# A change to a kernel

A Trainium2 kernel in Tile. Each change is traced through the code before it is run; then its result is given, and at the end why.

## The inputs

From the reference program:

~~~python
kernel_name = 'mk_seq_postln_d1_jaxref_r4_00c25b'
~~~

The reference program's inputs, by name, type and shape:

~~~text
L0_attn_hidden_states: float32 [8, 1024, 256]
L0_attn_Wq: float32 [256, 256]
L0_attn_bq: float32 [256]
L0_attn_Wk: float32 [256, 256]
L0_attn_bk: float32 [256]
L0_attn_Wv: float32 [256, 256]
L0_attn_bv: float32 [256]
L0_attn_Wo: float32 [256, 256]
L0_attn_bo: float32 [256]
L0_attn_gru_const: float32 [1, 16, 1, 1]
L0_attn_gru_W: float32 [8, 16]
L0_attn_gru_b: float32 [8]
L0_attn_rel_embed: float32 [80, 16]
L0_ffn_Wr: float32 [8, 256]
L0_ffn_W1: float32 [8, 256, 1024]
L0_ffn_b1: float32 [8, 1024]
L0_ffn_W2: float32 [8, 1024, 256]
L0_ffn_b2: float32 [8, 256]
L0_ffn_fw1: float32 [256, 1024]
L0_ffn_fb1: float32 [1024]
L0_ffn_fw2: float32 [1024, 256]
L0_ffn_fb2: float32 [256]
~~~

## The kernel

This version passes the check below. Parts that the changes do not touch are left out, as marked.

~~~python
import math
from contextlib import ExitStack
import numpy as np
import concourse.bass as bass
import concourse.tile as tile
from concourse import mybir
from concourse.masks import make_identity
from concourse._compat import with_exitstack
F32 = mybir.dt.float32
BF16 = mybir.dt.bfloat16
I32 = mybir.dt.int32
F32R = mybir.dt.float32r
# ... lines 13 to 15 left out
PSUM = bass.MemoryType.PSUM
DRAM = bass.MemoryType.DRAM
P = 128
H, D = 16, 16
NG, HG = 4, 4
E = H * D
# ... lines 22 to 24 left out
CH = 512
REACH = 192
NEAR = 2
EDGE = (NEAR + 1) * P - 1
STRIP = 2 * EDGE + 2
WIN = P + 2 * REACH
HALF = P // 2
# ... lines 32 to 35 left out
HP = 2
# ... lines 37 to 43 left out
FULL, GRAN = 3, 256
# ... lines 45 to 83 left out
):
    nc = tc.nc
    B, N, _ = x.shape
    T = B * N
    NI = N // P
    NCH = N // CH
    IPC = CH // P
    NK = E // P
    NF = FF // P
    CAP = capacity(T)
    assert CAP % P == 0 and N % CH == 0
# ... lines 95 to 97 left out
    keep = ctx.enter_context(tc.tile_pool(name="keep", bufs=1))
    dram = ctx.enter_context(tc.tile_pool(name="dram", bufs=1, space=DRAM))
    xd = dram.tile([ROWS, E + META], F32, name="xd")
    yd = dram.tile([FB0 + 1, E], F32, name="yd")
    ident = keep.tile([P, P], F32, name="ident")
    make_identity(nc, ident)
# ... lines 104 to 107 left out
    def layernorm(ypool, ys, outs, tag):
# ... lines 109 to 115 left out
        nc.vector.tensor_scalar(rstd, mv[:, :, 1], EPS, None, ALU.add)
        rs = ypool.tile([P, n], F32, tag=f"rs{tag}", name="rs")
        nc.gpsimd.tensor_tensor(rs, rstd, neghalf[:, :n], ALU.pow)
        for t, (y, o) in enumerate(zip(ys, outs)):
            nc.vector.tensor_scalar(
                o, y, mv[:, t, 0:1], rs[:, t : t + 1], ALU.subtract, ALU.mult
            )
    with ExitStack() as at:
        cst = at.enter_context(tc.tile_pool(name="cst", bufs=1))
        perb = at.enter_context(tc.tile_pool(name="perb", bufs=2))
        once = at.enter_context(tc.tile_pool(name="once", bufs=1))
        work = at.enter_context(tc.tile_pool(name="work", bufs=2))
        rt = at.enter_context(tc.tile_pool(name="rt", bufs=1))
        ps_s = at.enter_context(tc.tile_pool(name="ps_s", bufs=2, space=PSUM))
        ps_m = at.enter_context(tc.tile_pool(name="ps_m", bufs=1, space=PSUM))
        ps_x = at.enter_context(tc.tile_pool(name="ps_x", bufs=1, space=PSUM))
        ps_o = at.enter_context(tc.tile_pool(name="ps_o", bufs=1, space=PSUM))
# ... lines 133 to 148 stand in the diff
                    "(t p) e -> p t e", p=P
                ),
# ... lines 151 to 156 stand in the diff
        nc.sync.dma_start(
            out=gb_ld.rearrange("p g o -> p (g o)"), in_=gru_b.to_broadcast([P, 8])
        )
        gw_ld = cst.tile([P, 2, 4], F32, name="gw_ld")
        nc.sync.dma_start(out=gw_ld.rearrange("p g o -> p (g o)"), in_=gru_w)
        gc_sb = cst.tile([P, H], F32, name="gc_sb")
        nc.sync.dma_start(out=gc_sb, in_=gru_c.to_broadcast([P, H]))
        wq_sb = cst.tile([P, NK, E], F32, name="wq_sb")
        wk_sb = cst.tile([P, NK, E], F32, name="wk_sb")
        bq_sb = cst.tile([P, NK], F32, name="bq_sb")
        bk_sb = cst.tile([P, NK], F32, name="bk_sb")
        for sb, src in ((wk_sb, wk), (wq_sb, wq)):
            for k in range(NK):
                nc.scalar.dma_start(
                    out=sb[:, k, :].rearrange("p (h d) -> p h d", d=D),
                    in_=src[k * P : (k + 1) * P, :].rearrange("p (h w) -> p h w", w=32)[
                        :, :, :D
                    ],
                )
        for h in range(H):
            k, r = divmod(h * D, P)
            nc.scalar.dma_start(
                out=bk_sb[r : r + D, k : k + 1],
                in_=kcl[8:9, h * 32 : h * 32 + D].rearrange("o d -> d o"),
            )
            nc.scalar.dma_start(
                out=bq_sb[r : r + D, k : k + 1],
                in_=bq[(h % HG) * 32 : (h % HG) * 32 + D, h // HG : h // HG + 1],
            )
        wv_sb = cst.tile([P, NK, E], F32, name="wv_sb")
        wr_sb = cst.tile([P, NK, NE], F32, name="wr_sb")
        wo_sb = cst.tile([P, NK, E], F32, name="wo_sb")
        bo_sb = cst.tile([P, E], F32, name="bo_sb")
        bv_sb = cst.tile([P, E], F32, name="bv_sb")
        def later_weights():
            for sb, src in ((wv_sb, wv), (wr_sb, wr)):
                nc.sync.dma_start(out=sb, in_=src.rearrange("(k p) m -> p k m", p=P))
            nc.sync.dma_start(out=bv_sb, in_=bv.to_broadcast([P, E]))
            nc.sync.dma_start(out=bo_sb, in_=wo[D : D + 1, :].to_broadcast([P, E]))
            for h in range(H):
                k, r = divmod(h * D, P)
                nc.sync.dma_start(
                    out=wo_sb[r : r + D, k, :], in_=wo[h * 32 : h * 32 + D, :]
                )
        scale = 1.0 / math.sqrt(D)
        nc.vector.tensor_scalar(wq_sb, wq_sb, scale, None, ALU.mult)
        nc.vector.tensor_scalar(bq_sb, bq_sb, scale, None, ALU.mult)
        gs = cst.tile([P, 2], F32, name="gs")
        nc.vector.tensor_reduce(gs, gw_ld, AX.X, ALU.add)
        gb = cst.tile([P, 2], F32, name="gb")
        nc.vector.tensor_reduce(gb, gb_ld, AX.X, ALU.add)
        wg = cst.tile([P, NK, H, 2], F32, name="wg")
        nc.vector.tensor_copy(
            wg.rearrange("p k h g -> p (k h) g"),
            gs.unsqueeze(1).to_broadcast([P, NK * H, 2]),
        )
        for base, sign in ((0, 1), (D - 1, -1)):
            nc.gpsimd.affine_select(
                out=wg, in_=wg, compare_op=ALU.is_ge, fill=0.0, base=base,
                pattern=[[sign * P, NK], [-sign * D, H], [0, 2]], channel_multiplier=sign,
            )
        anti = cst.tile([P, P], F32, name="anti")
        nc.gpsimd.memset(anti, 0.0)
        nc.gpsimd.affine_select(
            out=anti, in_=anti, compare_op=ALU.not_equal, fill=1.0, base=-(P - 1),
# ... lines 222 to 253 left out
        strip = work.tile([H, STRIP], F32, tag="bias", name="strip")
        buckets = bucket_of(np.arange(STRIP) - EDGE)
        cuts = [0, *(np.flatnonzero(np.diff(buckets)) + 1), STRIP]
        for lo, hi in zip(cuts[:-1], cuts[1:]):
# ... lines 258 to 262 left out
        back = work.tile([H, STRIP], F32, tag="bias", name="back")
        for lo, hi in zip(cuts[:-1], cuts[1:]):
# ... lines 265 to 289 left out
        farb = cst.tile([P, 2, H], F32, name="farb")
        for side, bk in enumerate((int(farn[0]), int(far[0]))):
# ... lines 292 to 296 left out
        gd = [dram.tile([H, N], F32, name=f"gd{i}") for i in range(2)]
        qd = [dram.tile([3, E, N], BF16, name=f"qd{i}") for i in range(2)]
        kd = [dram.tile([3, E, N], BF16, name=f"kd{i}") for i in range(2)]
        dd = [dram.tile([3, E, N // 2], BF16, name=f"dd{i}") for i in range(2)]
        fd = [dram.tile([3, NI, H, N], BF16, name=f"fd{i}") for i in range(2)]
# ... lines 302 to 311 left out
        QS = [cst.tile([R_ALL, HP, N], BF16, name=f"qs{i}") for i in range(3)]
        KS = [cst.tile([R_ALL, HP, N], BF16, name=f"ks{i}") for i in range(3)]
        KD = [cst.tile([R_SHIFT, HP, N // 2], BF16, name=f"ks_d{i}") for i in range(2)]
# ... lines 315 to 333 left out
        def clearing():
            for rows in (xd[:, :], yd[1:, :]):
                per, width = rows.shape[0] // P, rows.shape[1]
                spread = rows.rearrange("(p n) e -> p n e", p=P)
                for lo in range(0, per, 4):
                    n = min(4, per - lo)
                    nc.sync.dma_start(
                        out=spread[:, lo : lo + n, :],
                        in_=zero[:, :, :width].to_broadcast([P, n, width]),
                    )
                    for _ in range(4):
                        yield
            nc.sync.dma_start(out=yd[0:1, :], in_=zero[0:1, 0, :E])
        def first_part(n, parts, rest):
            after(n, lambda: nc.scalar.copy(parts[:, 0, :], rest))
            after(n + 1, lambda: nc.gpsimd.tensor_tensor(
                rest, rest, parts[:, 0, :], ALU.subtract
            ))
        def second_part(n, parts, rest):
            after(n, lambda: nc.scalar.copy(parts[:, 1, :], rest))
            after(n + 1, lambda: nc.gpsimd.tensor_tensor(
                parts[:, 2, :], rest, parts[:, 1, :], ALU.subtract
            ))
        class Batch:
            pass
        def first_parts(parts, rest):
            nc.scalar.copy(parts[:, 0, :], rest)
            nc.gpsimd.tensor_tensor(rest, rest, parts[:, 0, :], ALU.subtract)
        def last_parts(parts, rest):
            nc.scalar.copy(parts[:, 1, :], rest)
            nc.gpsimd.tensor_tensor(parts[:, 2, :], rest, parts[:, 1, :], ALU.subtract)
        BANK, HELD, SLOW, FREE, ODD = range(5)
        waiting = []
        def after(n, what):
            waiting.append([n, what])
# ... lines 369 to 372 left out
                waiting.remove(w)
                w[1]()
        def prologue(b, pieces):
            me = batches[b]
            xT = once.tile([P, NK, N], F32, tag="xT", name=f"xT{b}")
            for n in range(NI // 2):
                yield BANK
                pt = bank("pt")
                ptv = pt.rearrange("p (k t n) -> p k t n", k=NK, t=2)
                for k in range(NK):
                    for t in range(2):
                        nc.tensor.transpose(
                            ptv[:, k, t, :], pieces[n][:, t, k * P : (k + 1) * P], ident
                        )
                yield HELD
                nc.scalar.copy(
# ... lines 389 to 539 stand in the diff
            for j in range(0, NI, 2):
                yield BANK
                pv = bank("pv")
                pvv = pv.rearrange("p (j e) -> p j e", j=2)
                for jj in range(2):
                    for k in range(NK):
                        nc.tensor.matmul(
                            pvv[:, jj, :],
                            xT[:, k, (j + jj) * P : (j + jj + 1) * P],
                            wv_sb[:, k, :],
                            start=(k == 0),
                            stop=(k == NK - 1),
                        )
                yield SLOW
                for jj in range(2):
                    nc.vector.tensor_tensor(
                        v[:, j + jj, :, 0:D],
                        pvv[:, jj, :].rearrange("p (h d) -> p h d", h=H),
# ... lines 558 to 564 stand in the diff
                xt[:, t : t + 2, :E], xt[:, t : t + 2, :E],
                bo_sb.unsqueeze(1).to_broadcast([P, 2, E]), ALU.add,
            )
        def epilogue(b, me):
            xt, oD = me.xt, me.oD
            for t in range(0, NI, 2):
                yield BANK
                po = bank("po")
                pov = po.rearrange("p (t e) -> p t e", t=2)
                for tt in range(2):
                    for k in range(NK):
                        nc.tensor.matmul(
                            pov[:, tt, :],
                            oD[:, k, (t + tt) * P : (t + tt + 1) * P],
                            wo_sb[:, k, :],
                            start=(k == 0),
                            stop=(k == NK - 1),
                        )
                yield SLOW
                nc.vector.tensor_tensor(
                    xt[:, t : t + 2, :E], xt[:, t : t + 2, :E], pov, ALU.add
                )
            mv = rt.tile([P, NI, 2], F32, tag="mva", name="mva")
            for t in range(NI):
                if t % 2 == 0:
                    yield FREE
                st = rt.tile([P, 6], F32, tag="sta", name="sta", bufs=2)
                nc.vector.bn_stats(st, xt[:, t, :E])
                nc.vector.bn_aggr(mv[:, t, :], st)
            yield FREE
            rs = rt.tile([P, NI], F32, tag="rsa", name="rsa")
            nc.gpsimd.tensor_tensor(rs, mv[:, :, 1], eps_c, ALU.add)
            nc.gpsimd.tensor_tensor(rs, rs, neghalf, ALU.pow)
            off = rt.tile([P, NI], F32, tag="offa", name="offa")
            nc.gpsimd.tensor_tensor(off, mv[:, :, 0], rs, ALU.mult)
            nc.gpsimd.tensor_tensor(off, zero[:, 0, :NI], off, ALU.subtract)
            yield FREE
            for t in range(NI):
                if t % 2 == 0:
                    yield FREE
                nc.scalar.activation(
                    xt[:, t, :E], xt[:, t, :E], AF.Identity,
                    bias=off[:, t : t + 1], scale=rs[:, t : t + 1],
                )
            lg = rt.tile([P, NI, NE], F32, tag="lg", name="lg")
            for t in range(0, NI, 2):
                yield BANK
                px = bank("px")
                pxv = px.rearrange("p (t k n) -> p t k n", t=2, k=NK)
                for tt in range(2):
                    for k in range(NK):
                        nc.tensor.transpose(
                            pxv[:, tt, k, :], xt[:, t + tt, k * P : (k + 1) * P], ident
                        )
                yield HELD
                x1T = rt.tile([P, 2, NK, P], F32, tag="x1T", name="x1T")
                nc.scalar.copy(x1T.rearrange("p t k n -> p (t k n)"), px)
                yield BANK
                pl = bank("pl")[:, : 2 * NE].rearrange("p (t e) -> p t e", t=2)
                for tt in range(2):
                    for k in range(NK):
                        nc.tensor.matmul(
                            pl[:, tt, :], x1T[:, tt, k, :], wr_sb[:, k, :],
                            start=(k == 0), stop=(k == NK - 1),
                        )
                yield HELD
                nc.scalar.copy(lg[:, t : t + 2, :], pl)
            def small(tag, *shape):
                return rt.tile([P, *shape], F32, tag=tag, name=f"{tag}{b}")
            def over_e(a):
                return a.unsqueeze(2).to_broadcast([P, NI, NE])
            mult, add, sub = (
# ... lines 637 to 703 left out
            for e in range(NE):
                yield FREE
                if e:
                    sub(stay, stay, spill)
                mult(who, match[:, e, :], stay)
                running(e)
                yield BANK
                pc = count(e)
                yield SLOW
                nc.vector.tensor_scalar(
                    place[:, :, e], pc, float(e * CAP - 1), None, ALU.add
                )
                nc.vector.scalar_tensor_tensor(
                    spill, pc, float(CAP), who, ALU.is_gt, ALU.mult
# ... lines 718 to 720 left out
            yield FREE
# ... lines 722 to 725 left out
            yield BANK
            pc = count(NE)
            yield SLOW
            nc.vector.tensor_scalar(fbrow, pc, float(FB0 - 1), None, ALU.add)
            if b == B - 1:
                yield BANK
                pf = bank("pf")[:, : NE + 1]
                nc.tensor.matmul(pf, ones, now[:, :, NI - 1], start=True, stop=True)
                yield SLOW
                nc.vector.tensor_copy(counts, pf)
            ts = slice(b * NI, (b + 1) * NI)
            ss = [small(f"s{k}", NI) for k in range(TOP_K)]
            yield FREE
            for k in range(TOP_K):
                mult(oh[k], oh[k], place)
                mult(top[k], top[k], both)
                mult(xt[:, :, M_W + k], top[k], stay)
            add(xt[:, :, M_W], xt[:, :, M_W], fell)
            yield FREE
            for k in range(TOP_K):
                nc.vector.tensor_reduce(ss[k], oh[k], AX.X, ALU.add)
            yield FREE
            for k, s in enumerate(ss):
                diff = small(f"diff{k}", NI)
                sub(diff, fbrow, s)
                mult(diff, diff, fell)
                add(s, s, diff)
                nc.gpsimd.tensor_copy(slot_i[k][:, ts], s)
                add(xt[:, :, M_PL + k], s, ones[:, :NI])
            nc.gpsimd.tensor_scalar(
                xt[:, :, M_TOK], number, 1.0, float(b * N), ALU.mult, ALU.add
            )
            streams.start(scatters(b, xt))
        def scatters(b, xt):
            for t in range(NI):
                col = b * NI + t
                for k in range(TOP_K):
                    yield ODD
                    nc.gpsimd.indirect_dma_start(
                        out=xd[:, :],
                        out_offset=bass.IndirectOffsetOnAxis(
                            ap=slot_i[k][:, col : col + 1], axis=0
                        ),
                        in_=xt[:, t, :],
                        in_offset=None,
                    )
        batches = [Batch() for _ in range(B)]
# ... lines 773 to 779 stand in the diff
                    out=QS[u % 3][R_FAR:R_SHIFT],
                    in_=fd[b % 2][:, :, hp * HP : (hp + 1) * HP, :].rearrange(
                        "a j h n -> (a j) h n"
                    ),
                )
            src, dst = ((kd, KS[u % 3]), (dd, KD[u % 2]), (qd, QS[u % 3]))[which]
            for r, parts in enumerate(PRODUCTS):
                nc.sync.dma_start(
                    out=dst[r * D : (r + 1) * D],
                    in_=src[b % 2][parts[which != 2], heads, :].rearrange(
                        "(h d) n -> d h n", d=D
                    ),
                )
        def load_max_bias(u):
            hp = u % UB
            biasb = work.tile([P, HP * 2 * MWIN + HALF], BF16, tag="biasb", name=f"biasb{u}")
            view = biasb[:, : HP * 2 * MWIN].rearrange("p (h a u) -> p h a u", h=HP, a=2)
            sd = stripb[:, :, :]
            for a in range(2):
                nc.sync.dma_start(
                    out=view[:, :, a, :],
                    in_=bass.AP(
                        sd.tensor, sd.offset + (a * H + hp * HP) * STRIP,
# ... lines 803 to 806 left out
        def clear_max_bias(u):
# ... lines 808 to 810 left out
            nc.gpsimd.memset(view[:HALF, :, :, :HALF], 0.0)
            nc.gpsimd.memset(view[HALF:, :, :, MWIN - HALF :], 0.0)
        def load_bias(u):
            hp = u % UB
            bias = work.tile([P, HP, WIN], F32, tag="bias", name=f"bias{u}")
            nc.sync.dma_start(
                out=bias,
                in_=blocks[hp * HP : (hp + 1) * HP, :, :].rearrange("h p u -> p h u"),
            )
            units[u].bias, units[u].gates, units[u].gb = bias, {}, {}
        SPLIT = 3
        def load_gates(u, which):
            b, hp = divmod(u, UB)
            lo, hi = (near(0)[0], near(SPLIT - 1)[1]) if which == 0 else (
                near(SPLIT)[0], near(NI - 1)[1]
            )
            gates = rt.tile([P, HP, hi - lo], F32, tag=f"gates{which}", name=f"gates{u}")
            gr = gd[b % 2][:, :]
            nc.sync.dma_start(
                out=gates,
                in_=bass.AP(
                    gr.tensor, gr.offset + hp * HP * N + lo, [[0, P], [N, HP], [1, hi - lo]]
                ),
            )
            units[u].gates[which] = lo, gates
        def near(j):
            return max(j * P - REACH, 0), min((j + 1) * P + REACH, N)
        def gate_biases(u, j):
            me = units[u]
            lo, hi = near(j)
            off = lo - (j * P - REACH)
            at, gates = me.gates[int(j >= SPLIT)]
            gb_ = work.tile([P, HP, WIN], F32, tag="gb", name=f"gb{u}_{j}", bufs=4)
            nc.gpsimd.tensor_tensor(
                gb_[:, :, off : off + hi - lo],
                me.bias[:, :, off : off + hi - lo],
                gates[:, :, lo - at : hi - at],
                ALU.mult,
            )
            me.gb[j] = gb_
        def diagonal(u, i):
            b, hp = divmod(u, UB)
# ... lines 853 to 863 left out
        def half_scores(m, a, pm):
# ... lines 865 to 867 left out
            lo, hi = max(i - NEAR, 0), min(i + NEAR + 1, NI)
# ... lines 869 to 898 left out
            pm = ps_m.tile([P, CH], F32, tag="pm1", name="pm1")
# ... lines 900 to 905 left out
        def max_fold(m):
# ... lines 907 to 909 left out
            nc.vector.tensor_tensor_reduce(
# ... lines 911 to 913 left out
                scale=1.0,
# ... lines 915 to 919 left out
        def shift(u):
# ... lines 921 to 926 left out
            rows = rt.tile([HP * NI, 2, P], BF16, tag="row", name=f"row{u}", bufs=2)
# ... lines 928 to 933 left out
            def store():
                for a in range(2):
                    nc.sync.dma_start(
                        out=QS[u % 3][R_SHIFT + a : R_SHIFT + a + 1].rearrange(
                            "o h (i q) -> o (h i) q", q=P
                        ),
                        in_=rows[:, a, :],
                    )
# ... lines 942 to 954 left out
        def exps(u, j, c):
            me = units[u]
            sc = me.sc
            lo, hi = near(j)
            lo, hi = max(lo, c * CH), min(hi, (c + 1) * CH)
# ... lines 960 to 967 left out
            pr = work.tile([P, HP, CH], F32, tag="pr", name=f"pr{u}_{j}", bufs=5)
            nc.scalar.activation(pr, sc, AF.Exp)
            me.pr = (me.pr if c else []) + [pr]
        def products(u, j, prs):
            b, hp = divmod(u, UB)
# ... lines 973 to 982 left out
        def take_outputs(u):
# ... lines 984 to 1002 left out
            after(1, move_sums)
            after(3, lambda: nc.vector.reciprocal(me.sums, me.sums))
            after(4, move_back)
        def divide(u):
            b, hp = divmod(u, UB)
            me = units[u]
            pb = bank("pb")
# ... lines 1010 to 1012 left out
            yield SLOW
            nc.vector.tensor_tensor(me.osb, me.osb, pb, ALU.mult)
            def store():
                if hp == 0:
                    batches[b].oD = once.tile([P, NK, N], F32, tag="oD", name=f"oD{b}")
                oD = batches[b].oD
                k, r0 = divmod(hp * HP * D, P)
                for c in range(NCH):
                    for h in range(HP):
                        r = (c * HP + h) * 32
                        nc.sync.dma_start(
                            out=oD[r0 + h * D : r0 + (h + 1) * D, k, c * CH : (c + 1) * CH],
                            in_=me.osb[r : r + D, :],
                        )
            after(1, store)
        OVER = 5
        class Streams:
# ... lines 1030 to 1035 left out
            def start(self, *gens):
                started = ([g, next(g, OVER)] for g in gens)
                self.of = self.of + [st for st in started if st[1] != OVER]
            def go(self, st):
                st[1] = next(st[0], OVER)
                self.moved.append(st)
                self.holder = st if st[1] in (HELD, SLOW) else None
# ... lines 1043 to 1048 left out
            def free(self, odd=True):
                tick()
                for st in list(self.of):
                    if (st[1] == FREE or odd and st[1] == ODD) and st not in self.moved:
# ... lines 1053 to 1055 left out
                self.of = [st for st in self.of if st[1] != OVER]
            def bank(self, others=True):
                if self.holder:
                    return
                if self.own:
                    self.go([self.own.pop(0), BANK])
                    return
                for st in self.of:
                    if others and st[1] == BANK and st not in self.moved:
                        self.go(st)
                        self.of.sort(key=lambda x: x is st)
                        break
            def step(self):
                self.held()
                self.free()
                self.bank()
            def drain(self):
# ... lines 1073 to 1081 stand in the diff
            for which in range(3):
                load_unit(u, which)
            load_max_bias(u)
            clear_max_bias(u)
        load_bias(0)
        for which in range(2):
            load_gates(0, which)
        for m in range(LEAD):
            if m:
                max_fold(m - 1)
            if m == STEPS:
                streams.drain()
                streams.own.append(shift(0))
            streams.held()
            max_first(m)
            streams.free()
            streams.bank()
            max_second(m)
        streams.drain()
        for j in range(2):
            gate_biases(0, j)
        G = UNITS * STEPS
        def rows(b):
            yield FREE
            load_x(b)
            for _ in range(3):
                yield FREE
            for t in range(0, NI, 2):
                if t % 4 == 0:
                    yield FREE
# ... lines 1112 to 1118 stand in the diff
                yield FREE
                yield from prologue(b + 1, pieces)
        for g in range(G + 12):
            u, s = divmod(g, STEPS)
            j, c = divmod(s, NCH)
            b, sb = divmod(g, UB * STEPS)
            m = g + LEAD
            if g < G:
                if sb == 12:
                    assert not streams.of or streams.of[0][0].__name__ == "scatters"
                    if b:
                        streams.start(epilogue(b - 1, batches[b - 1]))
                    streams.start(begin(b))
                if sb == 60:
                    streams.start(rows(b))
                if u + 2 < UNITS:
# ... lines 1135 to 1149 left out
            streams.held()
# ... lines 1151 to 1155 left out
            streams.free(c == 1)
            if c == 1 and 1 < g < G + NCH:
                pu, pj = (u, j - 1) if j else (u - 1, NI - 1)
                products(pu, pj, prs)
            if c == 1 and g < G:
                prs = units[u].pr
            if u and s == DIVIDE_AT:
                streams.own.append(divide(u - 1))
            if s == SHIFT_AT and u + 1 < UNITS:
                streams.own.append(shift(u + 1))
            behind = c == 0 and streams.read == SLOW
            others = s + 1 != SHIFT_AT
            if not behind:
                streams.bank(others)
            if m < G and g < G:
                max_second(m, c == 0 and not behind and not streams.holder)
            if behind:
                streams.bank(others)
            if g < G and c == 0:
                gu, gj = divmod(g // 2 + 2, NI)
                if gu < UNITS:
                    gate_biases(gu, gj)
# ... lines 1178 to 1183 stand in the diff
        wpool = ex.enter_context(tc.tile_pool(name="wpool", bufs=2))
        tok = ex.enter_context(tc.tile_pool(name="tok", bufs=4))
        hid = ex.enter_context(tc.tile_pool(name="hid", bufs=2))
        sm = ex.enter_context(tc.tile_pool(name="sm", bufs=3))
        ps_t = ex.enter_context(tc.tile_pool(name="ps_t", bufs=2, space=PSUM))
        ps_h = ex.enter_context(tc.tile_pool(name="ps_h", bufs=4, space=PSUM))
        ps_y = ex.enter_context(tc.tile_pool(name="ps_y", bufs=2, space=PSUM))
        b1_sb = wpool.tile([P, NE + 1, NF], F32, name="b1_sb", bufs=1)
        nc.sync.dma_start(out=b1_sb, in_=b1)
        place1 = wpool.tile([P, IPC], F32, name="place1", bufs=1)
        nc.gpsimd.iota(
            place1, pattern=[[P, IPC]], base=1, channel_multiplier=1,
            allow_small_or_imprecise_dtypes=True,
        )
        of = out.rearrange("b n e -> (b n) e")
        def load_rows(row, size, tag="xs", bufs=3):
            xs = tok.tile(
                [P, size // P, E + META], F32, tag=tag, name=f"xs{row}", bufs=bufs
# ... lines 1202 to 1207 left out
        def chunk(e, row, size, xs, w1_sb, w2_sb, b2_sb):
            n = size // P
            xsT = hid.tile([P, NK, CH], F32, tag="xsT", name=f"xsT{row}")
            for k in range(NK):
                pt = ps_t.tile([P, CH], F32, tag="pt", name=f"pt{row}_{k}")
                for t in range(n):
                    nc.tensor.transpose(
                        pt[:, t * P : (t + 1) * P], xs[:, t, k * P : (k + 1) * P], ident
                    )
                nc.scalar.copy(xsT[:, k, :size], pt[:, :size])
            def small(tag, dt=F32):
                return sm.tile([P, IPC], dt, tag=tag, name=f"{tag}{row}")[:, :n]
            ends = []
            for k in range(TOP_K):
                end = small(f"end{k}")
                nc.vector.scalar_tensor_tensor(
                    end, xs[:, :n, M_PL + k], float(row), place1[:, :n],
                    ALU.subtract, ALU.is_equal,
                )
                if e < NE:
                    nc.vector.scalar_tensor_tensor(
                        end, xs[:, :n, M_PL + 1 - k], float(e * CAP), end,
                        ALU.is_le, ALU.mult,
                    )
                ends.append(end)
            end = ends[0]
            if e < NE:
                end = small("end")
                nc.vector.tensor_tensor(end, ends[0], ends[1], ALU.add)
            dst = small("dst")
            nc.vector.scalar_tensor_tensor(
                dst, end, -float(FAR_AWAY), xs[:, :n, M_TOK], ALU.mult, ALU.add
            )
            nc.vector.tensor_scalar(dst, dst, float(FAR_AWAY), None, ALU.add)
            dst_i = small("dst_i", I32)
            nc.vector.tensor_copy(dst_i, dst)
            if e < NE:
                def pick(tag, a, b_):
                    t0, t1 = small(tag), small(tag + "t")
                    nc.vector.tensor_tensor(t0, ends[0], a, ALU.mult)
                    nc.vector.tensor_tensor(t1, ends[1], b_, ALU.mult)
                    nc.vector.tensor_tensor(t0, t0, t1, ALU.add)
# ... lines 1250 to 1268 left out
            for f in range(NF):
# ... lines 1270 to 1278 left out
                nc.scalar.activation(
                    hT[:, f, :size], ph[:, :size], AF.Gelu, bias=b1_sb[:, e, f : f + 1],
                    scale=1.0,
# ... lines 1282 to 1284 left out
                py = ps_y.tile([P, E], F32, tag="py", name=f"py{row}_{t}")
# ... lines 1286 to 1332 left out
        rest = CAP - FULL * CH
# ... lines 1334 to 1402 left out
def kernel(**inputs):
# ... lines 1404 to 1408 left out
    args = [
        nc.dram_tensor(name, a.shape, mybir.dt.from_np(a.dtype), kind="ExternalInput").ap()
# ... lines 1411 to 1413 left out
    args.append(nc.dram_tensor("out_0_dram", shape, F32, kind="ExternalOutput").ap())
# ... lines 1415 to 1418 left out
~~~

## The check

Each version is built for the chip and then run in the instruction-level simulator with its race detector on. The run must end, and the outputs must be finite and agree with the reference within bounds. A version can fail by a data race, a semaphore race, a deadlock, NaN or inf, wrong values, a read of memory that it has not written, or a refusal by the build. The simulator fills memory that was never written with NaN and refuses most reads of bytes that still belong to an earlier tile. Tile gives a tile its slot at its first write; tiles of one tag take their slots in the order in which the code first writes them, while other ready work may be reordered; a deadlock over slots is found when the kernel is built.

## Change 1, to the kernel above

~~~diff
--- before.py
+++ after.py
@@ -133,16 +133,19 @@
         UB = H // HP
         STEPS = NI * NCH
         UNITS = B * UB
+        banks = [(ps_x, "bank")]
         def bank(name):
-            return ps_x.tile([P, CH], F32, tag="bank", name=name)
+            pool, tag = banks[0]
+            banks.append(banks.pop(0))
+            return pool.tile([P, CH], F32, tag=tag, name=name)
         def load_x(b):
             xt = perb.tile([P, NI, E + META], F32, tag="xt", name=f"xt{b}")
             nc.sync.dma_start(
                 out=xt[:, :, :E], in_=x[b].rearrange("(t p) e -> p t e", p=P)
             )
             batches[b].xt = xt
-        def load_piece(b, n):
-            xp = work.tile([P, 2, E], F32, tag="xp", name=f"xp{b}_{n}", bufs=3)
+        def load_piece(b, n, tag="xp", bufs=3):
+            xp = work.tile([P, 2, E], F32, tag=tag, name=f"xp{b}_{n}", bufs=bufs)
             nc.sync.dma_start(
                 out=xp,
                 in_=x[b, n * 2 * P : (n + 1) * 2 * P, :].rearrange(
@@ -151,6 +154,7 @@
             )
             return xp
         first_pieces = [load_piece(0, n) for n in range(3)]
+        first_pieces.append(load_piece(0, 3, "rest", 2))
         emb = work.tile([NBUCKET, H], F32, tag="osb", name="emb", bufs=1)
         nc.sync.dma_start(out=emb, in_=rel)
         gb_ld = cst.tile([P, 2, 4], F32, name="gb_ld")
@@ -389,151 +393,10 @@
                     xT[:, :, n * 2 * P : (n + 1) * 2 * P],
                     pt.rearrange("p (k n) -> p k n", k=NK),
                 )
-                if n + 3 < NI // 2:
+                if len(pieces) < NI // 2:
                     pieces.append(load_piece(b, len(pieces)))
-            z = work.tile([P, NI, H, 2], F32, tag="z", name="z", bufs=1)
-            for t in range(0, NI, 4):
-                yield BANK
-                pg = bank("pg")[:, : 8 * H].rearrange("p (t m) -> p t m", t=4)
-                for tt in range(4):
-                    for k in range(NK):
-                        nc.tensor.matmul(
-                            pg[:, tt, :],
-                            xT[:, k, (t + tt) * P : (t + tt + 1) * P],
-                            wg[:, k].rearrange("p h g -> p (h g)"),
-                            start=(k == 0),
-                            stop=(k == NK - 1),
-                        )
-                yield SLOW
-                nc.vector.tensor_tensor(
-                    z[:, t : t + 4].rearrange("p t h g -> p (t h) g"),
-                    pg.rearrange("p t (h g) -> p (t h) g", g=2),
-                    gb.unsqueeze(1).to_broadcast([P, 4 * H, 2]),
-                    ALU.add,
-                )
-            yield FREE
-            z = z.rearrange("p t h g -> p (t h) g")
-            nc.scalar.activation(z, z, AF.Tanh, scale=0.5)
-            yield FREE
-            nc.gpsimd.tensor_scalar(z, z, 0.5, 0.5, ALU.mult, ALU.add)
-            g3 = rt.tile([P, NI, 3, H], F32, tag="g", name="g")
-            g = g3[:, :, 0, :]
-            za, zb = (z[:, :, i].rearrange("p (t h) -> p t h", t=NI) for i in range(2))
-            nc.gpsimd.tensor_tensor(
-                g, zb, gc_sb.unsqueeze(1).to_broadcast([P, NI, H]), ALU.mult
-            )
-            nc.gpsimd.tensor_scalar(g, g, 1.0, -1.0, ALU.mult, ALU.add)
-            nc.gpsimd.tensor_tensor(g, g, za, ALU.mult)
-            nc.gpsimd.tensor_scalar(g, g, 1.0, 2.0, ALU.mult, ALU.add)
-            for side in range(2):
-                nc.gpsimd.tensor_tensor(
-                    g3[:, :, 1 + side, :], g,
-                    farb[:, side, :].unsqueeze(1).to_broadcast([P, NI, H]), ALU.mult,
-                )
-            yield FREE
-            yield BANK
-            pr = bank("pr")
-            nc.tensor.matmul(
-                pr[:, : NI * H].rearrange("p (t h) -> p t h", t=NI), anti, g,
-                start=True, stop=True,
-            )
-            yield HELD
-            me.grev = rt.tile([P, NI, H], F32, tag="grev", name="grev", bufs=2)
-            nc.scalar.copy(me.grev.rearrange("p t h -> p (t h)"), pr[:, : NI * H])
-            for c in range(NCH):
-                yield BANK
-                pt = bank("pgt")[: 3 * H, :]
-                for i in range(IPC):
-                    nc.tensor.transpose(
-                        pt[:, i * P : (i + 1) * P],
-                        g3[:, c * IPC + i].rearrange("p s h -> p (s h)"),
-                        ident,
-                    )
-                yield HELD
-                gT = rt.tile([H, CH], F32, tag="gT", name="gT", bufs=2)
-                nc.scalar.copy(gT, pt[:H, :])
-                parts = work.tile([3 * H, 3, CH], BF16, tag="parts", name="parts", bufs=3)
-                nc.scalar.copy(parts[:, 0, :], pt)
-                yield SLOW
-                rest = work.tile([3 * H, CH], F32, tag="rest", name="rest")
-                nc.vector.tensor_tensor(rest, pt, parts[:, 0, :], ALU.subtract)
-                def store(c=c, gT=gT, parts=parts):
-                    nc.sync.dma_start(
-                        out=gd[b % 2][:, c * CH : (c + 1) * CH], in_=gT
-                    )
-                    for side in range(2):
-                        for j in range(NI):
-                            lo, hi = ((j + 1) * P + REACH, N) if side == 0 else (
-                                0, j * P - REACH
-                            )
-                            lo, hi = max(lo, c * CH), min(hi, (c + 1) * CH)
-                            if lo < hi:
-                                nc.sync.dma_start(
-                                    out=fd[b % 2][:, j, :, lo:hi].rearrange(
-                                        "a h n -> h a n"
-                                    ),
-                                    in_=parts[
-                                        (1 + side) * H : (2 + side) * H, :,
-                                        lo - c * CH : hi - c * CH,
-                                    ],
-                                )
-                second_part(1, parts, rest)
-                after(3, store)
-            def halves(m):
-                ms = slice(m * P, (m + 1) * P)
-                for c in range(NCH):
-                    for w_sb, b_sb, dst in ((wk_sb, bk_sb, kd), (wq_sb, bq_sb, qd)):
-                        yield BANK
-                        cs = slice(c * CH, (c + 1) * CH)
-                        bias = b_sb[:, m : m + 1]
-                        pq = bank("pq")
-                        for k in range(NK):
-                            nc.tensor.matmul(
-                                pq, w_sb[:, k, ms], xT[:, k, cs],
-                                start=(k == 0), stop=(k == NK - 1),
-                            )
-                        yield HELD
-                        parts = work.tile([P, 3, CH], BF16, tag="parts", name="parts", bufs=3)
-                        nc.scalar.activation(
-                            parts[:, 0, :], pq, AF.Identity, bias=bias, scale=1.0
-                        )
-                        pv = pq.rearrange("p (j a n) -> p j a n", a=2, n=HALF)
-                        if dst is kd:
-                            second = rt.tile([P, CH // 2], F32, tag="second", name="second")
-                            sv = second.rearrange("p (j n) -> p j n", n=HALF)
-                            nc.scalar.activation(
-                                sv, pv[:, :, 1, :], AF.Identity, bias=bias, scale=1.0
-                            )
-                        yield SLOW
-                        rest = work.tile([P, CH], F32, tag="rest", name="rest")
-                        nc.vector.scalar_tensor_tensor(
-                            rest, pq, bias, parts[:, 0, :], ALU.add, ALU.subtract
-                        )
-                        second_part(1, parts, rest)
-                        after(3, lambda t=parts, dst=dst, cs=cs: nc.sync.dma_start(
-                            out=dst[b % 2][:, ms, cs].rearrange("a r n -> r a n"), in_=t
-                        ))
-                        if dst is kd:
-                            dif = rt.tile([P, CH // 2], F32, tag="dif", name="dif")
-                            dparts = work.tile(
-                                [P, 3, CH // 2], BF16, tag="dparts", name="dparts"
-                            )
-                            nc.vector.scalar_tensor_tensor(
-                                dif.rearrange("p (j n) -> p j n", n=HALF),
-                                pv[:, :, 0, :], bias, sv, ALU.add, ALU.subtract,
-                            )
-                            first_part(1, dparts, dif)
-                            second_part(3, dparts, dif)
-                            after(5, lambda t=dparts, c=c: nc.sync.dma_start(
-                                out=dd[b % 2][
-                                    :, ms, c * (CH // 2) : (c + 1) * (CH // 2)
-                                ].rearrange("a r n -> r a n"),
-                                in_=t,
-                            ))
-                def done():
-                    me.rows = (m + 1) * P
-                after(6, done)
-            yield from halves(0)
+            streams.start(gating(b, xT))
+            yield from halves(b, xT, 0)
             v = perb.tile([P, NI, H, D + 1], F32, tag="v", name=f"v{b}")
             me.v = v
             nc.gpsimd.memset(v[:, :, :, D : D + 1], 1.0)
@@ -558,7 +421,155 @@
                         bv_sb.rearrange("p (h d) -> p h d", h=H),
                         ALU.add,
                     )
-            yield from halves(1)
+            yield from halves(b, xT, 1)
+        def gating(b, xT):
+            me = batches[b]
+            z = work.tile([P, NI, H, 2], F32, tag="z", name="z", bufs=1)
+            for t in range(0, NI, 4):
+                yield BANK
+                pg = bank("pg")[:, : 8 * H].rearrange("p (t m) -> p t m", t=4)
+                for tt in range(4):
+                    for k in range(NK):
+                        nc.tensor.matmul(
+                            pg[:, tt, :],
+                            xT[:, k, (t + tt) * P : (t + tt + 1) * P],
+                            wg[:, k].rearrange("p h g -> p (h g)"),
+                            start=(k == 0),
+                            stop=(k == NK - 1),
+                        )
+                yield SLOW
+                nc.vector.tensor_tensor(
+                    z[:, t : t + 4].rearrange("p t h g -> p (t h) g"),
+                    pg.rearrange("p t (h g) -> p (t h) g", g=2),
+                    gb.unsqueeze(1).to_broadcast([P, 4 * H, 2]),
+                    ALU.add,
+                )
+            yield FREE
+            z = z.rearrange("p t h g -> p (t h) g")
+            nc.scalar.activation(z, z, AF.Tanh, scale=0.5)
+            yield FREE
+            nc.gpsimd.tensor_scalar(z, z, 0.5, 0.5, ALU.mult, ALU.add)
+            g3 = rt.tile([P, NI, 3, H], F32, tag="g", name="g")
+            g = g3[:, :, 0, :]
+            za, zb = (z[:, :, i].rearrange("p (t h) -> p t h", t=NI) for i in range(2))
+            nc.gpsimd.tensor_tensor(
+                g, zb, gc_sb.unsqueeze(1).to_broadcast([P, NI, H]), ALU.mult
+            )
+            nc.gpsimd.tensor_scalar(g, g, 1.0, -1.0, ALU.mult, ALU.add)
+            nc.gpsimd.tensor_tensor(g, g, za, ALU.mult)
+            nc.gpsimd.tensor_scalar(g, g, 1.0, 2.0, ALU.mult, ALU.add)
+            for side in range(2):
+                nc.gpsimd.tensor_tensor(
+                    g3[:, :, 1 + side, :], g,
+                    farb[:, side, :].unsqueeze(1).to_broadcast([P, NI, H]), ALU.mult,
+                )
+            yield FREE
+            yield BANK
+            pr = bank("pr")
+            nc.tensor.matmul(
+                pr[:, : NI * H].rearrange("p (t h) -> p t h", t=NI), anti, g,
+                start=True, stop=True,
+            )
+            yield HELD
+            me.grev = rt.tile([P, NI, H], F32, tag="grev", name="grev", bufs=2)
+            nc.scalar.copy(me.grev.rearrange("p t h -> p (t h)"), pr[:, : NI * H])
+            for c in range(NCH):
+                yield BANK
+                pt = bank("pgt")[: 3 * H, :]
+                for i in range(IPC):
+                    nc.tensor.transpose(
+                        pt[:, i * P : (i + 1) * P],
+                        g3[:, c * IPC + i].rearrange("p s h -> p (s h)"),
+                        ident,
+                    )
+                yield HELD
+                gT = rt.tile([H, CH], F32, tag="gT", name="gT", bufs=2)
+                nc.scalar.copy(gT, pt[:H, :])
+                parts = work.tile([3 * H, 3, CH], BF16, tag="parts", name="parts", bufs=3)
+                nc.scalar.copy(parts[:, 0, :], pt)
+                yield SLOW
+                rest = work.tile([3 * H, CH], F32, tag="rest", name="rest")
+                nc.vector.tensor_tensor(rest, pt, parts[:, 0, :], ALU.subtract)
+                def store(c=c, gT=gT, parts=parts):
+                    nc.sync.dma_start(
+                        out=gd[b % 2][:, c * CH : (c + 1) * CH], in_=gT
+                    )
+                    for side in range(2):
+                        for j in range(NI):
+                            lo, hi = ((j + 1) * P + REACH, N) if side == 0 else (
+                                0, j * P - REACH
+                            )
+                            lo, hi = max(lo, c * CH), min(hi, (c + 1) * CH)
+                            if lo < hi:
+                                nc.sync.dma_start(
+                                    out=fd[b % 2][:, j, :, lo:hi].rearrange(
+                                        "a h n -> h a n"
+                                    ),
+                                    in_=parts[
+                                        (1 + side) * H : (2 + side) * H, :,
+                                        lo - c * CH : hi - c * CH,
+                                    ],
+                                )
+                second_part(1, parts, rest)
+                after(3, store)
+            def done():
+                me.gated = True
+            after(4, done)
+        def halves(b, xT, m):
+            me = batches[b]
+            ms = slice(m * P, (m + 1) * P)
+            for c in range(NCH):
+                for w_sb, b_sb, dst in ((wk_sb, bk_sb, kd), (wq_sb, bq_sb, qd)):
+                    yield BANK
+                    cs = slice(c * CH, (c + 1) * CH)
+                    bias = b_sb[:, m : m + 1]
+                    pq = bank("pq")
+                    for k in range(NK):
+                        nc.tensor.matmul(
+                            pq, w_sb[:, k, ms], xT[:, k, cs],
+                            start=(k == 0), stop=(k == NK - 1),
+                        )
+                    yield HELD
+                    parts = work.tile([P, 3, CH], BF16, tag="parts", name="parts", bufs=3)
+                    nc.scalar.activation(
+                        parts[:, 0, :], pq, AF.Identity, bias=bias, scale=1.0
+                    )
+                    pv = pq.rearrange("p (j a n) -> p j a n", a=2, n=HALF)
+                    if dst is kd:
+                        second = rt.tile([P, CH // 2], F32, tag="second", name="second")
+                        sv = second.rearrange("p (j n) -> p j n", n=HALF)
+                        nc.scalar.activation(
+                            sv, pv[:, :, 1, :], AF.Identity, bias=bias, scale=1.0
+                        )
+                    yield SLOW
+                    rest = work.tile([P, CH], F32, tag="rest", name="rest")
+                    nc.vector.scalar_tensor_tensor(
+                        rest, pq, bias, parts[:, 0, :], ALU.add, ALU.subtract
+                    )
+                    second_part(1, parts, rest)
+                    after(3, lambda t=parts, dst=dst, cs=cs: nc.sync.dma_start(
+                        out=dst[b % 2][:, ms, cs].rearrange("a r n -> r a n"), in_=t
+                    ))
+                    if dst is kd:
+                        dif = rt.tile([P, CH // 2], F32, tag="dif", name="dif")
+                        dparts = work.tile(
+                            [P, 3, CH // 2], BF16, tag="dparts", name="dparts"
+                        )
+                        nc.vector.scalar_tensor_tensor(
+                            dif.rearrange("p (j n) -> p j n", n=HALF),
+                            pv[:, :, 0, :], bias, sv, ALU.add, ALU.subtract,
+                        )
+                        first_part(1, dparts, dif)
+                        second_part(3, dparts, dif)
+                        after(5, lambda t=dparts, c=c: nc.sync.dma_start(
+                            out=dd[b % 2][
+                                :, ms, c * (CH // 2) : (c + 1) * (CH // 2)
+                            ].rearrange("a r n -> r a n"),
+                            in_=t,
+                        ))
+            def done():
+                me.rows = (m + 1) * P
+            after(6, done)
         def add_bias(b, t):
             xt = batches[b].xt
             nc.gpsimd.tensor_tensor(
@@ -773,7 +784,7 @@
         units = [Batch() for _ in range(UNITS)]
         def load_unit(u, which):
             b, hp = divmod(u, UB)
-            assert batches[b].rows >= (hp + 1) * HP * D
+            assert batches[b].gated and batches[b].rows >= (hp + 1) * HP * D
             heads = slice(hp * HP * D, (hp + 1) * HP * D)
             if which == 2:
                 nc.sync.dma_start(
@@ -1073,9 +1084,9 @@
                 while self.of or self.own or self.holder or waiting:
                     self.step()
         streams = Streams()
+        batches[0].rows, batches[0].gated = 0, False
         streams.start(prologue(0, first_pieces))
-        batches[0].rows = 0
-        while batches[0].rows < P:
+        while batches[0].rows < P or not batches[0].gated:
             streams.step()
         clear = clearing()
         for u in range(2):
@@ -1112,7 +1123,7 @@
                 add_bias(b, t)
         def begin(b):
             if b + 1 < B:
-                batches[b + 1].rows = 0
+                batches[b + 1].rows, batches[b + 1].gated = 0, False
                 yield FREE
                 pieces = [load_piece(b + 1, n) for n in range(3)]
                 yield FREE
@@ -1178,6 +1189,7 @@
             if u and s == 1:
                 take_outputs(u - 1)
             next(clear, None)
+        banks += [(ps_m, "pm0"), (ps_m, "pm1")]
         streams.start(epilogue(B - 1, batches[B - 1]))
         streams.drain()
     with ExitStack() as ex:
~~~

### Trace

**1. Hunks in order.**
- `bank()`: takes pool and tag from a rotating list `banks`, at first `[(ps_x, "bank")]`.
- `load_piece`: gains `tag` and `bufs`. A fourth first piece goes to tag `"rest"`, bufs 2, in `work`.
- Prologue: the append condition becomes `len(pieces) < NI // 2`. The gate section becomes a generator `gating`, started beside `halves(b, xT, 0)`. `halves` becomes a sibling function with `b, xT, m`.
- `load_unit`: the assert also wants `batches[b].gated`.
- Start loop: runs until `rows >= P` and `gated`. `begin` resets both.
- End: `banks += [(ps_m, "pm0"), (ps_m, "pm1")]` before the last epilogue.

**2. The bank list with one entry.** `pool, tag = banks[0]` and then `banks.append(banks.pop(0))` leave the same single entry. Every call up to the end of the main loop asks `ps_x` for tag `"bank"`, shape [128, 512] F32, 2048 bytes, one bank, as before. `bank` only reads the name `banks` from the enclosing function, and `banks +=` stands in that same function, so the name stays bound.

**3. The fourth piece.** Is `x[0, 3*2P : 4*2P]` inside x? The old code loaded pieces 0 to 2 (rows 0 to 767), and `N % CH == 0` makes N at least 1024. Piece 3 covers rows 768 to 1023, which exist. The slot needs 2 * 256 * 4 = 2048 bytes per partition. `rest` is [P, CH] F32, also 2048 bytes, from a pool with default bufs 2, so neither size nor count grows.

**4. Slot order of `"rest"`.** Piece 3 is written first by a DMA. Its last readers are the four transposes at n = 3. The visible later `rest` tiles are written in SLOW stages of `gating` and `halves`, both started after those transposes. The first takes the other slot, and the second waits for transposes that depend only on `ident`, the piece and the bank. Those never depend on a later `rest`, so the printed lines form no cycle. Lines 222 to 333 are partly left out; a use of `"rest"` there cannot be judged.

**5. The append condition.** With N = 1024, NI // 2 = 4. Batch 0 starts with length 4: no append at n = 0..3, and `pieces[3]` is present. Batch 1 starts with length 3: n = 0 appends piece 3, later trips append nothing. That equals the old `n + 3 < 4`. With 8 pieces, batch 0 would append piece 4 at n = 0, and so on up to 7 at n = 3; indices stay ahead of n.

**6. Starting a stream from inside a stream.** The last prologue piece resumes from HELD, copies to `xT`, and calls `streams.start(gating(b, xT))` inside `go`. `start` rebinds `self.of`. Could an outer assignment drop the new stream? `free` iterates `list(self.of)` and filters the current `self.of` afterwards. `bank` sorts `self.of` after `go` and breaks. The dangerous form is `self.of + [...]` in an outer `start` whose `next` starts another one: the old list would be read first. The outer starts only reach `yield BANK` of the prologue at n = 0 or `yield FREE` of `begin`, so this nesting does not arise. The new generator runs to its own `yield BANK`, touching only the `z` tile object. The body of `held` is left out.

**7. Sharing one PSUM bank between two streams.** `bank()` returns at once while `self.holder` is set. `gating` takes pg, then SLOW releases it before its next BANK; `halves` takes pq, HELD, SLOW. So a second bank tile is not taken while the first still has untraced readers. In `halves`, `pv[:, :, 0, :]` is read into `dif` in the same SLOW resume as `rest`, before its next yield. The sort key `x is st` puts the mover last, so neither stream starves.

**8. Shared rotating tags.** `parts` (bufs 3) and `rest` (bufs 2) are now written alternately by both streams. A `rest` has its last read in `after(2)`, and a `parts` in `after(3)`. Suppose bank users follow each other every two steps: writes at 0, 2, 4 leave the first `rest` read out before the third, and parts 0 stored before the fourth. Where tracing falls closer, the older tile's copy, subtract and DMA still need no data from the newer one, so it is a wait and no cycle if they are also traced ahead of the newer tile's write, since `tc.manual_schedule()` fixes each engine's order. `dif`, `second`, `dparts` belong to `halves` alone; `g`, `gT`, `z`, `grev` to `gating` alone.

**9. Captured names in deferred work.** `second_part` and `first_part` receive their tiles as arguments. The stores bind `t=parts, dst=dst, cs=cs`, `c=c` and `gT=gT`. `ms`, `b` and `m` are fixed within one `halves` call, so overlapping calls cannot exchange them. `done` in the second call is a separate closure with m = 1.

**10. Is `gated` true only after the stores?** The last trip of `gating` at c = 1 registers copy at 1, subtract at 2, `store` at 3; without another yield, `done` is registered at 4. The writes of `gd` and `fd` are therefore traced before the flag rises, and `grev` earlier still. `load_unit` reads `fd`, and `load_gates` reads `gd`, both behind the assert or the start loop. DRAM tiles are tracked, so the traced order yields waits on DMA completion, which the Trainium skill's DMA page names as the needed ordering.

**11. Can the new assert fire?** Batch 0: the loop steps until `gated` and `rows >= 128`; `rows` was set to 0 and `gated` to False before `start`. `streams.drain()` in the lead loop empties `of` before g = 12. Batch 1: `begin` starts at sb 12 and its first units are needed about two units before the end, near sb 96. Gating needs 2 + 1 + 2 = 5 bank turns after 4 transposing turns, shared in rotation with the halves and, from batch 2 on, the epilogue. Some 80 steps cover that. The later assert on `scatters` meets the same total of bank turns.

**12. Early use of `wv_sb`.** The start loop may now step longer into the v section. The old loop already ran six ticks past `halves(0)`, which enters it, so its weights had to be traced before. The call of `later_weights` is left out.

**13. Operands of `gating`.** `wg`, `gb`, `gc_sb`, `farb`, `anti` are created before the stream starts. The Pool instructions use SBUF tiles only; PSUM is read by ScalarE and VectorE. No engine changed.

**14. The last epilogue with three banks.** `pm1` is [P, CH] F32 in `ps_m`, the same shape as a bank tile. The allocation of `pm0` is in a left-out line. `ps_m` has bufs 1; the max work ends when m reaches G, before this point. Each printed epilogue matmul group begins with `start=(k == 0)` or `start=True`, so stale written-bits of `pm0`/`pm1` are cleared. The two groups in one bank run one after the other, which the PSUM page of the Trainium skill allows, since a clear drops bits and not data. The last `divide` was queued within the 12 extra trips. Slot waits come from the tile tracker.

**15. Weighing.** No printed line leads to a fault. The riskiest new access is piece 3 in a `"rest"` slot; it is closed by `streams.start(gating(b, xT))` and `yield from halves(b, xT, 0)` standing after the transposes that read it. What remains is a hidden use of `"rest"` before the prologue, or hidden scheduler code that dislikes a nested start. The forecast is that the version passes.

Verdict before the run: it passes the check (chance of passing: 84 in 100).

### Result

The version passed the check. It also gave the right result on a Trainium2 chip.

## Why change 1 passed

A near version produced NaN or inf:

~~~text
NonfiniteError: gd0_368 has 16384 nan elements, 11.11111111111111%
~~~

From that version to this one:

~~~diff
--- before.py
+++ after.py
@@ -513,5 +513,7 @@
                 second_part(1, parts, rest)
                 after(3, store)
-                me.gated = c + 1 == NCH
+            def done():
+                me.gated = True
+            after(4, done)
         def halves(b, xT, m):
             me = batches[b]
~~~

The easiest place to break is the moment at which `gated` rises. `gating` does not write `gd` and `fd` itself: it registers `after(3, store)`, so the DMAs are traced some ticks later. Tile can order only accesses that the code has already written, so a read traced before `store` gets no wait on it. That rule comes from how Tile tracks accesses in program order, and the message fits it.

The passing version registers `after(4, done)` behind the last `after(3, store)`. The start loop `while batches[0].rows < P or not batches[0].gated` and the assert in `load_unit` therefore stay closed until both stores are traced.

The near version set `me.gated = c + 1 == NCH` directly after registering the store. Its numbers fit `load_gates(0, 0)`: with N = 1024, `near(0)[0]` is 0 and `near(2)[1]` is 576, so the read holds 128 * 2 * 576 = 147456 elements. The chunk c = 1 begins at column 512, so 64 columns are unwritten: 128 * 2 * 64 = 16384, which is 11.11%. The c = 0 store had been traced and the c = 1 store had not. The reading call is inferred from these counts, since the message names only `gd0_368`. The reads of `fd` were likely early too.

The trace in hindsight. Step 10 decided it: copy at 1, subtract at 2, `store` at 3, `done` at 4, so the flag follows the last store.

Step 3 is incomplete in "The old code loaded pieces 0 to 2": the old prologue also appended piece 3 at n = 0, since 0 + 3 < 4. Its conclusion that the rows exist stands.

Step 6 is false in "The outer starts only reach": `epilogue` (a `yield BANK`), `rows` (a `yield FREE`) and `scatters` (a `yield ODD`) are started too. None starts another stream before its first yield, so the conclusion stands.

Steps 4, 6, 12 and 14 rested partly on left-out lines: other uses of `"rest"`, the body of `held`, the `later_weights` call and the shape of `pm0`. The pass settles these for the tested inputs. Step 11's step budget was an estimate; the pass shows the assert held.

To carry over. When a flag that gates DRAM reads moves into a separately scheduled stream, check that it rises only after the deferred stores are traced, not when they are registered.
